# First full version: group norm, multi-query attention and factored 3×3 convolution per image, on five hand-synchronised engines with split-float32r matmuls

A Trainium2 kernel in raw Bass, reviewed for correctness before it was run.

## The reference

~~~python
import numpy as np
import jax
import jax.numpy as jnp
def _softmax(x, axis=-1):
    return jax.nn.softmax(x, axis=axis)
def _gelu(x):
    return jax.nn.gelu(x, approximate=True)
def _silu(x):
    return jax.nn.silu(x)
def _sigmoid(x):
    return jax.nn.sigmoid(x)
def _layernorm(x, axis=-1, eps=1e-5):
    m = jnp.mean(x, axis=axis, keepdims=True)
    v = jnp.var(x, axis=axis, keepdims=True)
    return (x - m) / jnp.sqrt(v + eps)
def _scatter_add(tgt, idx, src, axis=0):
    return tgt.at[idx].add(src)
def _segment_sum(src, seg, n):
    return jax.ops.segment_sum(src, seg, n)
kernel_name = 'mk_conv_preact_d2_conv_nchw512_ab1c07'
def setup_inputs(seed: int = 0):
    np.random.seed(seed)
    _w = jnp.asarray
    def _rec_inputs():
        import jax
        import jax.numpy as jnp
        _gk = jax.random.key(seed)
        x = -0.0002928 + 1 * jax.random.normal(jax.random.fold_in(_gk, 1), (8, 512, 32, 32), jnp.float32)
        return x
    x = _rec_inputs()
    def _L0_conv_setup():
        import jax, jax.numpy as jnp
        import numpy as np
        DIM = 512
        NUM_HEADS = 8
        KEY_DIM = 64
        VALUE_DIM = 64
        key = jax.random.key(seed)
        k1, k2, k3, k4, k5 = jax.random.split(key, 5)
        s = DIM ** (-0.5)
        x = jax.random.normal(k1, (8, DIM, 32, 32), dtype=jnp.float32)
        query_proj = jax.random.normal(k2, (NUM_HEADS, KEY_DIM, DIM), dtype=jnp.float32) * s
        key_proj = jax.random.normal(k3, (DIM, KEY_DIM), dtype=jnp.float32) * s
        value_proj = jax.random.normal(k4, (DIM, VALUE_DIM), dtype=jnp.float32) * s
        out_proj = jax.random.normal(k5, (DIM, NUM_HEADS, VALUE_DIM), dtype=jnp.float32) * s
        return {'x': x, 'query_proj': query_proj, 'key_proj': key_proj, 'value_proj': value_proj, 'out_proj': out_proj}
    _L0_conv_all = _L0_conv_setup()
    _L0_conv_in = {k: v for k, v in _L0_conv_all.items() if k in ('query_proj', 'key_proj', 'value_proj', 'out_proj', )}
    del _L0_conv_all
    def _L1_conv_setup():
        import jax, jax.numpy as jnp
        import numpy as np
        key = jax.random.key(seed)
        k1, k2, k3, k4, k5 = jax.random.split(key, 5)
        B, Cin, H, W = (64, 512, 28, 28)
        Cout, Rout, Rin, KH, KW = (512, 128, 128, 3, 3)
        scale = 0.05
        return {'x': jax.random.normal(k1, (B, Cin, H, W), dtype=jnp.float32), 'first_factor': jax.random.normal(k2, (Rin, Cin), dtype=jnp.float32) * scale, 'core_tensor': jax.random.normal(k3, (Rout, Rin, KH, KW), dtype=jnp.float32) * scale, 'last_factor': jax.random.normal(k4, (Cout, Rout), dtype=jnp.float32) * scale, 'bias': jax.random.normal(k5, (Cout,), dtype=jnp.float32) * scale}
    _L1_conv_all = _L1_conv_setup()
    _L1_conv_in = {k: v for k, v in _L1_conv_all.items() if k in ('first_factor', 'core_tensor', 'last_factor', 'bias', )}
    del _L1_conv_all
    return {
        "x": x,
        "L0_conv_query_proj": _L0_conv_in["query_proj"],
        "L0_conv_key_proj": _L0_conv_in["key_proj"],
        "L0_conv_value_proj": _L0_conv_in["value_proj"],
        "L0_conv_out_proj": _L0_conv_in["out_proj"],
        "L1_conv_first_factor": _L1_conv_in["first_factor"],
        "L1_conv_core_tensor": _L1_conv_in["core_tensor"],
        "L1_conv_last_factor": _L1_conv_in["last_factor"],
        "L1_conv_bias": _L1_conv_in["bias"],
    }
def reference(x, L0_conv_query_proj, L0_conv_key_proj, L0_conv_value_proj, L0_conv_out_proj, L1_conv_first_factor, L1_conv_core_tensor, L1_conv_last_factor, L1_conv_bias):
    import jax
    import jax.numpy as jnp
    def _L0_conv_ref(x, query_proj, key_proj, value_proj, out_proj):
        import jax, jax.numpy as jnp
        import numpy as np
        DIM = 512
        NUM_HEADS = 8
        KEY_DIM = 64
        VALUE_DIM = 64
        s = x.shape
        B, C = (s[0], s[1])
        rx = x.reshape(B, C, -1).transpose(0, 2, 1)
        q = jnp.einsum('bnd,hkd->bnhk', rx, query_proj)
        k = jnp.einsum('bmd,dk->bmk', rx, key_proj)
        attn = jax.nn.softmax(jnp.einsum('bnhk,bmk->bnhm', q, k), axis=-1)
        v = jnp.einsum('bmd,dv->bmv', rx, value_proj)
        o = jnp.einsum('bnhm,bmv->bnhv', attn, v)
        result = jnp.einsum('bnhv,dhv->bnd', o, out_proj)
        return result.reshape(s)
    def _L1_conv_ref(x, first_factor, core_tensor, last_factor, bias):
        import jax, jax.numpy as jnp
        import numpy as np
        weight = jnp.einsum('pqhw,op,qi->oihw', core_tensor, last_factor, first_factor)
        out = jax.lax.conv_general_dilated(x, weight, window_strides=(1, 1), padding=((1, 1), (1, 1)), lhs_dilation=(1, 1), rhs_dilation=(1, 1), dimension_numbers=('NCHW', 'OIHW', 'NCHW'), feature_group_count=1)
        return out + bias[None, :, None, None]
    def _gn(v, G=32, eps=1e-5):
        B_, C_, H_, W_ = v.shape
        g = v.reshape(B_, G, C_ // G, H_, W_)
        m = jnp.mean(g, axis=(2, 3, 4), keepdims=True)
        s = jnp.var(g, axis=(2, 3, 4), keepdims=True)
        return ((g - m) / jnp.sqrt(s + eps)).reshape(v.shape)
    def _ln_c(v, eps=1e-6):
        m = jnp.mean(v, axis=1, keepdims=True)
        s = jnp.var(v, axis=1, keepdims=True)
        return (v - m) / jnp.sqrt(s + eps)
    def _ln_t(v, eps=1e-5):
        m = jnp.mean(v, axis=-1, keepdims=True)
        s = jnp.var(v, axis=-1, keepdims=True)
        return (v - m) / jnp.sqrt(s + eps)
    def _to_tokens(v):
        B_, C_, H_, W_ = v.shape
        return v.reshape(B_, C_, H_ * W_).transpose(0, 2, 1)
    def _from_tokens(t, like):
        B_, C_, H_, W_ = like.shape
        return t.transpose(0, 2, 1).reshape(B_, C_, H_, W_)
    x = x + _L0_conv_ref(_gn(x), L0_conv_query_proj, L0_conv_key_proj, L0_conv_value_proj, L0_conv_out_proj)
    x = x + _L1_conv_ref(_gn(x), L1_conv_first_factor, L1_conv_core_tensor, L1_conv_last_factor, L1_conv_bias)
    return x
_drawn_inputs = setup_inputs
def setup_inputs(seed=0):
    import zlib
    import numpy as np
    out = dict(_drawn_inputs(seed))
    spreads = {}
    factors = {}
    for name, (base, spread) in spreads.items():
        noise = np.random.default_rng([zlib.crc32(name.encode()), seed]).standard_normal(out[name].shape)
        drawn = base * np.exp(spread * noise) if base else spread * noise
        out[name] = jnp.asarray(drawn.astype(out[name].dtype))
    for name, factor in factors.items():
        out[name] = (out[name] * factor).astype(out[name].dtype)
    return out
~~~

## The kernel

A first version; none has passed the check yet.

The kernel keeps one image's activations on chip and runs both residual layers on it before storing it, looping over eight images with cumulative semaphores. Every large product outside the scores and their approximate maxima is made from rounded float32r high parts and residual low parts in three passes, so fast matmuls keep nearly float32 accuracy; the scores take the same three part products in two matmuls. Attention is pipelined over 16 sub-blocks (head × token half): approximate row maxima are computed one block ahead and folded into the score matmul as a 65th contraction row, and the softmax sums come from ones columns beside V. The convolution runs as first factor, nine shifted core taps on a zero-padded image, then last factor plus bias.

~~~python
from contextlib import ExitStack
import concourse.bass as bass
from concourse import mybir
F32 = mybir.dt.float32
F32R = mybir.dt.float32r
ALU = mybir.AluOpType
ACT = mybir.ActivationFunctionType
AX = mybir.AxisListType
P = 128
HALF = 512
def build_program(nc, x, query_proj, key_proj, value_proj, out_proj, first_factor, core_tensor, last_factor,
                  bias, out):
    BATCH, C, HGT, WID = x.shape
    N = HGT * WID
    HEADS, KD, _ = query_proj.shape
    VD = value_proj.shape[1]
    RANK = core_tensor.shape[0]
    TAPS = core_tensor.shape[2] * core_tensor.shape[3]
    KW = core_tensor.shape[3]
    CT = C // P
    PAIRS = HEADS // 2
    HALVES = N // HALF
    GROUP = C // 32
    assert KD == 64 and VD == 64 and RANK == P and HALVES == 2 and WID == 32 and HEADS * KD == C
    UNITS = PAIRS * HALVES
    SUBS = 2 * UNITS
    MT = N // P
    STEPS = MT // 2
    G = SUBS * STEPS
    QT = HALF // P
    LAG = 2
    PARTS = 2 * HALVES
    PADW, PADH = WID + 2, HGT + 2
    ROWS = HALF // WID
    def on_pool(g, i):
        return g % 2 == 1 and i == 1
    def lows_by_pool(g):
        return (g + 1) // 2
    def lows_by_dve(g):
        return 2 * (g + 1) - lows_by_pool(g)
    ctx = ExitStack()
    with ctx:
        def sb(name, shape, dt=F32):
            return ctx.enter_context(nc.sbuf_tensor(name, shape, dt))
        def sem(name):
            return ctx.enter_context(nc.semaphore(name))
        x1 = sb("x1", [P, CT, N])
        xh, xl = sb("xh", [P, CT, N], F32R), sb("xl", [P, CT, N], F32R)
        qa = sb("qa", [P, 2, 2, HALF], F32R)
        qb = sb("qb", [P, 2, 2, HALF], F32R)
        ka, kb = sb("ka", [P, N], F32R), sb("kb", [P, N], F32R)
        v1, v2 = sb("v1", [P, MT, P], F32R), sb("v2", [P, MT, P], F32R)
        pf = sb("pf", [P, 2, N])
        ph, pl = sb("ph", [P, 2, N], F32R), sb("pl", [P, 2, N], F32R)
        oth, otl = sb("oth", [P, CT, N], F32R), sb("otl", [P, CT, N], F32R)
        osum = sb("osum", [P, 2, HALF])
        rbc = sb("rbc", [64, 2, HALF])
        onorm = sb("onorm", [P, HALF])
        wqh, wql = sb("wqh", [P, CT, C], F32R), sb("wql", [P, CT, C], F32R)
        woh, wol = sb("woh", [P, CT, C], F32R), sb("wol", [P, CT, C], F32R)
        wkh, wkl = sb("wkh", [P, CT, P], F32R), sb("wkl", [P, CT, P], F32R)
        w1h, w1l = sb("w1h", [P, CT, P], F32R), sb("w1l", [P, CT, P], F32R)
        w2h, w2l = sb("w2h", [P, TAPS, P], F32R), sb("w2l", [P, TAPS, P], F32R)
        w3h, w3l = sb("w3h", [P, C], F32R), sb("w3l", [P, C], F32R)
        ident = sb("ident", [P, P])
        avg = sb("avg", [P, P])
        bias_raw, bias_col = sb("bias_raw", [CT, P]), sb("bias_col", [P, CT])
        stats = sb("stats", [P, CT, PARTS, 3])
        dmean, dsq, spread = (sb(n, [P, CT, PARTS]) for n in ("dmean", "dsq", "spread"))
        msum, gmean, vsum = (sb(n, [P, CT]) for n in ("msum", "gmean", "vsum"))
        gvar, rstd, neg_half = (sb(n, [P, CT]) for n in ("gvar", "rstd", "neg_half"))
        nmax2 = sb("nmax2", [P, QT, 2])
        nmax = sb("nmax", [P, 2, QT], F32R)
        sumt, rect = sb("sumt", [P, 2, QT]), sb("rect", [P, 2, QT])
        yh = ph[:].rearrange("p a b -> p (a b)")[:, 0:PADH * PADW].rearrange("p (r w) -> p r w", w=PADW)
        yl = pl[:].rearrange("p a b -> p (a b)")[:, 0:PADH * PADW].rearrange("p (r w) -> p r w", w=PADW)
        zh = qa[:, 0, :, :].rearrange("p a b -> p (a b)")
        zl = qb[:, 0, :, :].rearrange("p a b -> p (a b)")
        wq_raw = x1[:, 0:2, :].rearrange("p a b -> p (a b)").rearrange("p (t n) -> p t n", t=CT)
        wo_raw = x1[:, 2:4, :].rearrange("p a b -> p (a b)").rearrange("p (t n) -> p t n", t=CT)
        core_raw = pf[:].rearrange("p a b -> p (a b)")[:, 0:P * TAPS].rearrange("p (q t) -> p q t", t=TAPS)
        first_raw = osum[:, 0, :]
        kv_raw = osum[:, 1, :].rearrange("p (t n) -> p t n", t=CT)
        last_raw = onorm[:].rearrange("p (t n) -> p t n", t=CT)
        bounce = nc.dram_tensor("bounce", [2, HALF], F32, kind="Internal").ap()
        st = ctx.enter_context(nc.psum_tensor("st", [P, 2, 2, HALF], F32))
        ob = ctx.enter_context(nc.psum_tensor("ob", [P, 2, HALF], F32))
        ring = ctx.enter_context(nc.psum_tensor("ring", [P, 2, HALF], F32))
        st_bank = [st[:, 0, 0, :], st[:, 0, 1, :], st[:, 1, 0, :], st[:, 1, 1, :]]
        kv_turned = st[:, 1, :, :].rearrange("p a b -> p (a b)").rearrange("p (m n) -> p m n", n=P)
        weights_loaded, bias_loaded = sem("weights_loaded"), sem("bias_loaded")
        consts_ready = sem("consts_ready")
        wt_turned, wt_hi, wt_lo = sem("wt_turned"), sem("wt_hi"), sem("wt_lo")
        x_loaded = sem("x_loaded")
        stat_done, msum_done, vsum_done = sem("stat_done"), sem("msum_done"), sem("vsum_done")
        mean_made, mean_kept, dev_done, sq_done, spread_done = (
            sem(n) for n in ("mean_made", "mean_kept", "dev_done", "sq_done", "spread_done"))
        var_made, var_kept, rstd_done = sem("var_made"), sem("var_kept"), sem("rstd_done")
        norm_done, norm_hi, norm_lo = sem("norm_done"), sem("norm_hi"), sem("norm_lo")
        kv_made, kv_hi, kv_lo = sem("kv_made"), sem("kv_hi"), sem("kv_lo")
        v_turned, v_hi, v_lo = sem("v_turned"), sem("v_hi"), sem("v_lo")
        ring_made, max_read = sem("ring_made"), sem("max_read")
        q_hi, q_lo = sem("q_hi"), sem("q_lo")
        max_done, max_row = sem("max_done"), sem("max_row")
        st_made, exp_full, exp_hi = sem("st_made"), sem("exp_full"), sem("exp_hi")
        low_dve, low_pool = sem("low_dve"), sem("low_pool")
        av_made, o_kept = sem("av_made"), sem("o_kept")
        sums_turned, rec_done = sem("sums_turned"), sem("rec_done")
        rec_stored, rec_spread = sem("rec_stored"), sem("rec_spread")
        o_norm, o_hi, o_lo = sem("o_norm"), sem("o_hi"), sem("o_lo")
        op_made, x1_done = sem("op_made"), sem("x1_done")
        y_zeroed = sem("y_zeroed")
        y_made, y_hi, y_lo = sem("y_made"), sem("y_hi"), sem("y_lo")
        z_made, z_hi, z_lo = sem("z_made"), sem("z_hi"), sem("z_lo")
        last_made, last_done = sem("last_made"), sem("last_done")
        out_stored = sem("out_stored")
        ring_items = [("queries", 0)] + [("max", 0, n) for n in range(2 * QT)]
        for s in range(SUBS):
            if s + 1 < SUBS:
                ring_items += [("max", s + 1, n) for n in range(2 * QT)]
            if s % 2 == 0 and s // 2 + 1 < UNITS:
                ring_items.append(("queries", s // 2 + 1))
        RING = len(ring_items)
        MAXES = 2 * QT * SUBS
        place = {item: n for n, item in enumerate(ring_items)}
        TILES = CT * HALVES
        def three_pass(pe, bank, hi_lo_pairs):
            last = None
            for n, (wh, wl, ah, al) in enumerate(hi_lo_pairs):
                pe.matmul(bank, wh, ah, start=(n == 0), stop=False)
                pe.matmul(bank, wl, ah, start=False, stop=False)
                last = pe.matmul(bank, wh, al, start=False, stop=(n == len(hi_lo_pairs) - 1))
            return last
        def unit_slot(t, u):
            pair, j = u // HALVES, u % HALVES
            return t[:, pair, :].rearrange("p (r c) -> p r c", r=2)[:, :, j * (HALF // 2):(j + 1) * (HALF // 2)]
        turns = []
        for c in range(CT):
            turns.append(([wq_raw[:, t, c * P:(c + 1) * P] for t in range(CT)], wqh[:, c, :], wql[:, c, :]))
        for c in range(CT):
            turns.append(([wo_raw[:, t, c * P:(c + 1) * P] for t in range(CT)], woh[:, c, :], wol[:, c, :]))
        turns.append(([first_raw[:, c * P:(c + 1) * P] for c in range(CT)],
                      w1h[:].rearrange("p a b -> p (a b)"), w1l[:].rearrange("p a b -> p (a b)")))
        for t0 in range(0, TAPS, 4):
            t1 = min(t0 + 4, TAPS)
            turns.append(([core_raw[:, :, t] for t in range(t0, t1)],
                          w2h[:, t0:t1, :].rearrange("p a b -> p (a b)"),
                          w2l[:, t0:t1, :].rearrange("p a b -> p (a b)")))
        turns.append(([last_raw[:, t, :] for t in range(CT)], w3h[:], w3l[:]))
        N_LOADS = 7
        block = ctx.enter_context(nc.Block())
        @block.sync
        def _(sp):
            sp.dma_start(wq_raw, query_proj.rearrange("h k d -> (h k) d").rearrange("(t p) d -> p t d", p=P)
                         ).then_inc(weights_loaded, 16)
            sp.dma_start(wo_raw, out_proj.rearrange("d h v -> d (h v)").rearrange("(t p) n -> p t n", p=P)
                         ).then_inc(weights_loaded, 16)
            sp.dma_start(kv_raw[:, :, 0:KD], key_proj.rearrange("(t p) k -> p t k", p=P)).then_inc(weights_loaded, 16)
            sp.dma_start(kv_raw[:, :, KD:P], value_proj.rearrange("(t p) k -> p t k", p=P)
                         ).then_inc(weights_loaded, 16)
            sp.dma_start(first_raw, first_factor).then_inc(weights_loaded, 16)
            sp.dma_start(core_raw, core_tensor.rearrange("p q a b -> p q (a b)")).then_inc(weights_loaded, 16)
            sp.dma_start(last_raw, last_factor.rearrange("(t p) r -> p t r", p=P)).then_inc(weights_loaded, 16)
            sp.dma_start(bias_raw[:], bias.rearrange("(t p) -> t p", p=P)).then_inc(bias_loaded, 16)
            sp.wait_ge(wt_hi, len(turns) + 1)
            sp.wait_ge(wt_lo, len(turns) + 1)
            with sp.Fori(0, BATCH) as b:
                sp.wait_ge(out_stored, b * (CT * 16))
                sp.dma_start(x1[:].rearrange("p t (o n) -> p o t n", o=1),
                             x[bass.ds(b, 1)].rearrange("o (t p) h w -> p o t (h w)", p=P)
                             ).then_inc(x_loaded, 16)
                def max_to_row(s):
                    sp.wait_ge(max_done, b * SUBS + s + 1)
                    sp.dma_start(qb[64:65, (s // 2) % 2, s % 2, :].bitcast(F32), nmax[:, s % 2, :].bitcast(F32)).then_inc(max_row, 16)
                max_to_row(0)
                for s in range(SUBS + 1):
                    if s + 1 < SUBS:
                        max_to_row(s + 1)
                    if s >= 1:
                        r = (s - 1) % 2
                        sp.wait_ge(o_kept, b * SUBS + s)
                        sp.dma_start(sumt[:, r, :], osum[64:65, r, :]).then_inc(sums_turned, 16)
                        sp.wait_ge(rec_done, b * SUBS + s)
                        sp.dma_start(bounce[r:r + 1, :].rearrange("o (p c) -> (o p) c", c=QT), rect[:, r, :]
                                     ).then_inc(rec_stored, 16)
                        sp.wait_ge(rec_stored, (b * SUBS + s) * 16)
                        sp.dma_start(rbc[:, r, :], bounce[r:r + 1, :].to_broadcast([64, HALF])
                                     ).then_inc(rec_spread, 16)
                for c in range(CT):
                    sp.wait_ge(last_done, b * TILES + 2 * (c + 1))
                    sp.dma_start(out[bass.ds(b, 1), c * P:(c + 1) * P].rearrange("o p h w -> p o (h w)"),
                                 x1[:, c, :].rearrange("p (o n) -> p o n", o=1)).then_inc(out_stored, 16)
            sp.wait_ge(out_stored, BATCH * CT * 16)
        @block.gpsimd
        def _(pool):
            pool.memset(ident[:], 0.0).then_inc(consts_ready, 1)
            pool.memset(avg[:], 1.0 / (GROUP * PARTS)).then_inc(consts_ready, 1)
            pool.memset(neg_half[:], -0.5).then_inc(consts_ready, 1)
            pool.memset(v1[:].bitcast(F32), 1.0).then_inc(consts_ready, 1)
            pool.memset(v2[:].bitcast(F32), 0.0).then_inc(consts_ready, 1)
            pool.memset(kb[:].bitcast(F32), 1.0).then_inc(consts_ready, 1)
            pool.wait_ge(consts_ready, 6)
            pool.affine_select(out=ident[:], in_=ident[:], compare_op=ALU.not_equal, fill=1.0, base=0,
                               pattern=[[-1, P]], channel_multiplier=1).then_inc(consts_ready, 1)
            blocks = avg[:].rearrange("p (g j) -> p g j", j=GROUP)
            pool.affine_select(out=blocks, in_=blocks, compare_op=ALU.is_ge, fill=0.0, base=0,
                               pattern=[[-GROUP, P // GROUP], [0, GROUP]], channel_multiplier=1
                               ).then_inc(consts_ready, 1)
            pool.wait_ge(consts_ready, 8)
            pool.affine_select(out=blocks, in_=blocks, compare_op=ALU.is_ge, fill=0.0, base=GROUP - 1,
                               pattern=[[GROUP, P // GROUP], [0, GROUP]], channel_multiplier=-1
                               ).then_inc(consts_ready, 1)
            with pool.Fori(0, BATCH) as b:
                def inverse_sqrt(n):
                    pool.wait_ge(var_kept, b * 2 + n + 1)
                    pool.tensor_tensor(rstd[:], gvar[:], neg_half[:], ALU.pow).then_inc(rstd_done, 1)
                inverse_sqrt(0)
                for g in range(G):
                    for i in range(2):
                        if on_pool(g, i):
                            pool.wait_ge(exp_full, b * G + g + 1)
                            pool.wait_ge(exp_hi, b * G + g + 1)
                            if g >= 2:
                                pool.wait_ge(av_made, b * G + g - 1)
                            cols = slice(i * HALF, (i + 1) * HALF)
                            pool.tensor_tensor(pl[:, g % 2, cols], pf[:, g % 2, cols],
                                               ph[:, g % 2, cols].bitcast(F32), ALU.subtract).then_inc(low_pool, 1)
                inverse_sqrt(1)
        @block.scalar
        def _(act):
            def hi(dst, src, s):
                act.activation(dst, src, ACT.Copy).then_inc(s, 1)
            act.wait_ge(weights_loaded, N_LOADS * 16)
            hi(wkh[:], kv_raw, wt_hi)
            for n, (src, dh, dl) in enumerate(turns):
                act.wait_ge(wt_turned, n + 1)
                hi(dh, st_bank[n % 4][:, 0:len(src) * P], wt_hi)
            act.wait_ge(consts_ready, 9)
            with act.Fori(0, BATCH) as b:
                def norm_high(n, dst):
                    for c in range(CT):
                        act.wait_ge(norm_done, b * 2 * CT + n * CT + c + 1)
                        hi(dst[:, c, :], pf[:, c % 2, :], norm_hi)
                def query_high(u):
                    n = place["queries", u]
                    act.wait_ge(ring_made, b * RING + n + 1)
                    for a in range(2):
                        src = ring[a * 64:a * 64 + 64, n % 2, :]
                        hi(qa[0:64, u % 2, a, :], src, q_hi)
                        hi(qa[64:128, u % 2, a, :], src, q_hi)
                norm_high(0, xh)
                for j in range(HALVES):
                    act.wait_ge(kv_made, b * HALVES + j + 1)
                    cols = slice(j * HALF, (j + 1) * HALF)
                    hi(ka[0:64, cols], ob[0:64, j, :], kv_hi)
                    hi(kb[0:64, cols], ob[0:64, j, :], kv_hi)
                    act.wait_ge(norm_lo, b * 2 * CT + CT)
                    hi(pf[:, 0, cols], ob[:, j, :], kv_hi)
                act.wait_ge(v_turned, b + 1)
                hi(v1[:, :, 0:64], kv_turned[:, :, KD:P], v_hi)
                query_high(0)
                for s in range(SUBS + 3):
                    for k in range(STEPS):
                        g = s * STEPS + k
                        if s < SUBS:
                            act.wait_ge(st_made, b * G + g + 1)
                            if g >= 2:
                                act.wait_ge(low_dve, b * lows_by_dve(G - 1) + lows_by_dve(g - 2))
                                if lows_by_pool(g - 2):
                                    act.wait_ge(low_pool, b * lows_by_pool(G - 1) + lows_by_pool(g - 2))
                            scores = st[:, g % 2, :, :].rearrange("p a b -> p (a b)")
                            act.activation(pf[:, g % 2, :], scores, ACT.Exp).then_inc(exp_full, 1)
                            if g >= 2:
                                act.wait_ge(av_made, b * G + g - 1)
                            act.activation(ph[:, g % 2, :], scores, ACT.Exp).then_inc(exp_hi, 1)
                        if s < SUBS and k == 2 and s % 2 == 0 and s // 2 + 1 < UNITS:
                            query_high(s // 2 + 1)
                        if k == 2 and 1 <= s <= SUBS:
                            act.wait_ge(av_made, b * G + s * STEPS)
                            if s >= 3:
                                act.wait_ge(o_norm, b * SUBS + s - 2)
                            hi(osum[:, (s - 1) % 2, :], ob[:, (s - 1) % 2, :], o_kept)
                        if k == 3 and s >= 3 and s % 2 == 1 and s - 2 < SUBS:
                            u = (s - 2) // 2
                            act.wait_ge(o_norm, b * SUBS + 2 * (u + 1))
                            hi(unit_slot(oth, u), onorm[:].rearrange("p (r c) -> p r c", r=2), o_hi)
                norm_high(1, oth)
                for j in range(HALVES):
                    act.wait_ge(y_made, b * HALVES + j + 1)
                    act.wait_ge(y_zeroed, b * 4 + 4)
                    hi(yh[:, 1 + ROWS * j:1 + ROWS * (j + 1), 1:1 + WID],
                       ob[:, j, :].rearrange("p (r w) -> p r w", w=WID), y_hi)
                for j in range(HALVES):
                    act.wait_ge(z_made, b * HALVES + j + 1)
                    hi(zh[:, j * HALF:(j + 1) * HALF], ring[:, j, :], z_hi)
        def unit_slot(t, u):
            pair, j = u // HALVES, u % HALVES
            return t[:, pair, :].rearrange("p (r c) -> p r c", r=2)[:, :, j * (HALF // 2):(j + 1) * (HALF // 2)]
        @block.tensor
        def _(pe):
            pe.wait_ge(weights_loaded, N_LOADS * 16)
            pe.wait_ge(consts_ready, 9)
            for n, (src, dh, dl) in enumerate(turns):
                if n >= 4:
                    pe.wait_ge(wt_lo, n - 4 + 2)
                for t, tile in enumerate(src):
                    mm = pe.transpose(st_bank[n % 4][:, t * P:(t + 1) * P], tile, ident[:])
                mm.then_inc(wt_turned, 1)
            pe.wait_ge(bias_loaded, 16)
            pe.transpose(ring[:, 0, 0:CT], bias_raw[:], ident[0:CT, 0:CT]).then_inc(wt_turned, 1)
            pe.wait_ge(wt_lo, len(turns) + 2)
            with pe.Fori(0, BATCH) as b:
                def group_average(n):
                    pe.wait_ge(msum_done, b * 2 + n + 1)
                    if n == 1:
                        pe.wait_ge(x1_done, (b + 1) * TILES)
                    pe.matmul(st_bank[0][:, 0:CT], avg[:], msum[:], start=True, stop=True).then_inc(mean_made, 1)
                    pe.wait_ge(spread_done, b * 2 + n + 1)
                    pe.matmul(st_bank[1][:, 0:CT * PARTS], avg[:], spread[:].rearrange("p c q -> p (c q)"), start=True, stop=True).then_inc(var_made, 1)
                def ring_bank_free(n):
                    if n >= 2 and ring_items[n - 2][0] == "queries":
                        pe.wait_ge(q_lo, b * 2 * UNITS + 2 * (ring_items[n - 2][1] + 1))
                    elif n >= 2:
                        _, s, tile = ring_items[n - 2]
                        pe.wait_ge(max_read, b * MAXES + 2 * QT * s + tile + 1)
                def queries(u):
                    n = place["queries", u]
                    ring_bank_free(n)
                    pair, cols = u // HALVES, slice((u % HALVES) * HALF, (u % HALVES + 1) * HALF)
                    three_pass(pe, ring[:, n % 2, :],
                               [(wqh[:, c, pair * P:(pair + 1) * P], wql[:, c, pair * P:(pair + 1) * P],
                                 xh[:, c, cols], xl[:, c, cols]) for c in range(CT)]).then_inc(ring_made, 1)
                def max_scores(s, n):
                    r = place["max", s, n]
                    ring_bank_free(r)
                    if n == 0:
                        pe.wait_ge(q_hi, b * 4 * UNITS + 4 * (s // 2 + 1))
                    tile, j = n // 2, n % 2
                    pe.matmul(ring[:, r % 2, :], qa[:, (s // 2) % 2, s % 2, tile::QT],
                              ka[:, j * HALF:(j + 1) * HALF], start=True, stop=True).then_inc(ring_made, 1)
                def scores(g, i):
                    s, m = g // STEPS, 2 * (g % STEPS) + i
                    slot = (slice(None), (s // 2) % 2, s % 2, slice(None))
                    if i == 0 and g >= 2:
                        pe.wait_ge(exp_hi, b * G + g - 1)
                    bank = st[:, g % 2, i, :]
                    pe.matmul(bank, ka[:, m * P:(m + 1) * P], qa[slot], start=True, stop=False)
                    if i == 0 and g % STEPS == 0:
                        pe.wait_ge(q_lo, b * 2 * UNITS + 2 * (s // 2 + 1))
                        pe.wait_ge(max_row, (b * SUBS + s + 1) * 16)
                    mm = pe.matmul(bank, kb[0:65, m * P:(m + 1) * P], qb[0:65, (s // 2) % 2, s % 2, :],
                                   start=False, stop=True)
                    if i == 1:
                        mm.then_inc(st_made, 1)
                def outputs(g, i):
                    s, m = g // STEPS, 2 * (g % STEPS) + i
                    bank, cols = ob[:, s % 2, :], slice(i * HALF, (i + 1) * HALF)
                    if i == 0:
                        pe.wait_ge(exp_hi, b * G + g + 1)
                        if g % STEPS == 0 and s >= 2:
                            pe.wait_ge(o_kept, b * SUBS + s - 1)
                    pe.matmul(bank, v1[:, m, :], ph[:, g % 2, cols], start=(m == 0), stop=False)
                    pe.matmul(bank, v2[:, m, :], ph[:, g % 2, cols], start=False, stop=False)
                    if i == 0:
                        pe.wait_ge(low_dve, b * lows_by_dve(G - 1) + lows_by_dve(g))
                        if lows_by_pool(g):
                            pe.wait_ge(low_pool, b * lows_by_pool(G - 1) + lows_by_pool(g))
                    mm = pe.matmul(bank, v1[:, m, :], pl[:, g % 2, cols], start=False, stop=(m == MT - 1))
                    if i == 1:
                        mm.then_inc(av_made, 1)
                group_average(0)
                pe.wait_ge(norm_lo, b * 2 * CT + CT)
                for j in range(HALVES):
                    cols = slice(j * HALF, (j + 1) * HALF)
                    three_pass(pe, ob[:, j, :], [(wkh[:, c, :], wkl[:, c, :], xh[:, c, cols], xl[:, c, cols])
                                                 for c in range(CT)]).then_inc(kv_made, 1)
                queries(0)
                pe.wait_ge(kv_hi, b * 6 + 6)
                for m in range(MT):
                    mm = pe.transpose(kv_turned[:, m, :], pf[:, 0, m * P:(m + 1) * P], ident[:])
                mm.then_inc(v_turned, 1)
                pe.wait_ge(kv_lo, b * 2 + 2)
                for n in range(2 * QT):
                    max_scores(0, n)
                pe.wait_ge(v_lo, b + 1)
                for g in range(G + LAG):
                    s, k = g // STEPS, g % STEPS
                    ahead = g < G and s + 1 < SUBS and k < 2
                    for i in range(2):
                        if g < G:
                            scores(g, i)
                        if ahead:
                            max_scores(s + 1, 4 * k + i)
                    for i in range(2):
                        if g >= LAG:
                            outputs(g - LAG, i)
                        if ahead:
                            max_scores(s + 1, 4 * k + 2 + i)
                    if g < G and k == 2 and s % 2 == 0 and s // 2 + 1 < UNITS:
                        queries(s // 2 + 1)
                pe.wait_ge(o_lo, (b + 1) * UNITS)
                pe.wait_ge(exp_hi, (b + 1) * G)
                for n in range(TILES):
                    c, r = n // 2, n % 2
                    if n >= 4:
                        pe.wait_ge(x1_done, b * TILES + n - 3)
                    tok = slice(r * HALF + c * P, r * HALF + (c + 1) * P)
                    three_pass(pe, st_bank[n % 4], [(oth[:, p, tok], otl[:, p, tok], woh[:, p, :], wol[:, p, :])
                                                    for p in range(PAIRS)]).then_inc(op_made, 1)
                group_average(1)
                for j in range(HALVES):
                    cols = slice(j * HALF, (j + 1) * HALF)
                    for c in range(CT):
                        if j == 0:
                            pe.wait_ge(norm_lo, b * 2 * CT + CT + c + 1)
                        pe.matmul(ob[:, j, :], w1h[:, c, :], oth[:, c, cols], start=(c == 0), stop=False)
                        pe.matmul(ob[:, j, :], w1l[:, c, :], oth[:, c, cols], start=False, stop=False)
                        mm = pe.matmul(ob[:, j, :], w1h[:, c, :], otl[:, c, cols], start=False, stop=(c == CT - 1))
                    mm.then_inc(y_made, 1)
                pe.wait_ge(y_lo, b * 2 + 2)
                for j in range(HALVES):
                    def window(y, t):
                        return y[:, ROWS * j + t // KW:ROWS * j + t // KW + ROWS, t % KW:t % KW + WID]
                    three_pass(pe, ring[:, j, :], [(w2h[:, t, :], w2l[:, t, :], window(yh, t), window(yl, t))
                                                   for t in range(TAPS)]).then_inc(z_made, 1)
                for n in range(TILES):
                    c, j = n // 2, n % 2
                    if n < 2:
                        pe.wait_ge(z_lo, b * 2 + n + 1)
                    if n >= 4:
                        pe.wait_ge(last_done, b * TILES + n - 3)
                    cols = slice(j * HALF, (j + 1) * HALF)
                    three_pass(pe, st_bank[n % 4], [(w3h[:, c * P:(c + 1) * P], w3l[:, c * P:(c + 1) * P],
                                                     zh[:, cols], zl[:, cols])]).then_inc(last_made, 1)
                pe.wait_ge(last_done, (b + 1) * TILES)
        @block.vector
        def _(dve):
            def lo(dst, full, high, s):
                return dve.tensor_tensor(dst, full, high.bitcast(F32), ALU.subtract).then_inc(s, 1)
            dve.wait_ge(wt_hi, 1)
            lo(wkl[:], kv_raw, wkh[:], wt_lo)
            for n, (src, dh, dl) in enumerate(turns):
                dve.wait_ge(wt_hi, n + 2)
                lo(dl, st_bank[n % 4][:, 0:len(src) * P], dh, wt_lo)
            dve.wait_ge(wt_turned, len(turns) + 1)
            dve.tensor_copy(bias_col[:], ring[:, 0, 0:CT]).then_inc(wt_lo, 1)
            with dve.Fori(0, BATCH) as b:
                def statistics(n, c):
                    for j in range(HALVES):
                        dve.bn_stats(stats[:, c, 2 * j:2 * j + 2, :].rearrange("p a b -> p (a b)"), x1[:, c, j * HALF:(j + 1) * HALF]).then_inc(stat_done, 1)
                def normalise(n, dh, dl, eps=1e-5):
                    dve.wait_ge(stat_done, b * 4 * CT + (n + 1) * 2 * CT)
                    dve.tensor_reduce(msum[:], stats[:, :, :, 1], AX.X, ALU.add).then_inc(msum_done, 1)
                    dve.wait_ge(mean_made, b * 2 + n + 1)
                    dve.tensor_copy(gmean[:], st_bank[0][:, 0:CT]).then_inc(mean_kept, 1)
                    dve.wait_ge(mean_kept, b * 2 + n + 1)
                    for q in range(PARTS):
                        dve.tensor_tensor(dmean[:, :, q], stats[:, :, q, 1], gmean[:], ALU.subtract
                                          ).then_inc(dev_done, 1)
                    dve.wait_ge(dev_done, (b * 2 + n + 1) * PARTS)
                    dve.tensor_tensor(dsq[:], dmean[:], dmean[:], ALU.mult).then_inc(sq_done, 1)
                    dve.wait_ge(sq_done, b * 2 + n + 1)
                    dve.scalar_tensor_tensor(spread[:], dsq[:], float(N // PARTS), stats[:, :, :, 2],
                                             ALU.mult, ALU.add).then_inc(spread_done, 1)
                    dve.wait_ge(var_made, b * 2 + n + 1)
                    dve.tensor_reduce(vsum[:], st_bank[1][:, 0:CT * PARTS].rearrange("p (c q) -> p c q", q=PARTS),
                                      AX.X, ALU.add).then_inc(vsum_done, 1)
                    dve.wait_ge(vsum_done, b * 2 + n + 1)
                    dve.tensor_scalar(gvar[:], vsum[:], float(PARTS) / N, eps, ALU.mult, ALU.add
                                      ).then_inc(var_kept, 1)
                    dve.wait_ge(rstd_done, b * 2 + n + 1)
                    for c in range(CT + 1):
                        if c < CT:
                            if c >= 2:
                                dve.wait_ge(norm_lo, b * 2 * CT + n * CT + c - 1)
                            dve.tensor_scalar(pf[:, c % 2, :], x1[:, c, :], gmean[:, c:c + 1], rstd[:, c:c + 1],
                                              ALU.subtract, ALU.mult).then_inc(norm_done, 1)
                        if c >= 1:
                            dve.wait_ge(norm_hi, b * 2 * CT + n * CT + c)
                            lo(dl[:, c - 1, :], pf[:, (c - 1) % 2, :], dh[:, c - 1, :], norm_lo)
                def query_low(u):
                    n = place["queries", u]
                    dve.wait_ge(q_hi, b * 4 * UNITS + 4 * (u + 1))
                    for a in range(2):
                        rows = slice(a * 64, a * 64 + 64)
                        lo(qb[0:64, u % 2, a, :], ring[rows, n % 2, :], qa[rows, u % 2, a, :], q_lo)
                def reduce_max(s, n):
                    r = place["max", s, n]
                    dve.wait_ge(ring_made, b * RING + r + 1)
                    if n == 0 and s >= 1:
                        dve.wait_ge(max_done, b * SUBS + s)
                    dve.tensor_reduce(nmax2[:, n // 2, n % 2:n % 2 + 1], ring[:, r % 2, :], AX.X, ALU.max,
                                      negate=True).then_inc(max_read, 1)
                def join_max(s):
                    dve.wait_ge(max_read, b * MAXES + 2 * QT * (s + 1))
                    if s >= 2:
                        dve.wait_ge(max_row, (b * SUBS + s - 1) * 16)
                    dve.tensor_reduce(nmax[:, s % 2, :], nmax2[:], AX.X, ALU.min).then_inc(max_done, 1)
                def low(g, i):
                    if i == 0:
                        dve.wait_ge(exp_full, b * G + g + 1)
                        dve.wait_ge(exp_hi, b * G + g + 1)
                        if g >= 2:
                            dve.wait_ge(av_made, b * G + g - 1)
                    if not on_pool(g, i):
                        cols = slice(i * HALF, (i + 1) * HALF)
                        lo(pl[:, g % 2, cols], pf[:, g % 2, cols], ph[:, g % 2, cols], low_dve)
                dve.wait_ge(x_loaded, (b + 1) * 16)
                for c in range(CT):
                    statistics(0, c)
                normalise(0, xh, xl)
                for j in range(HALVES):
                    cols = slice(j * HALF, (j + 1) * HALF)
                    dve.wait_ge(kv_hi, b * 6 + 3 * (j + 1))
                    lo(ka[64:128, cols], ob[0:64, j, :], ka[0:64, cols], kv_lo)
                dve.wait_ge(v_hi, b + 1)
                lo(v2[:, :, 0:64], kv_turned[:, :, KD:P], v1[:, :, 0:64], v_lo)
                query_low(0)
                for n in range(2 * QT):
                    reduce_max(0, n)
                join_max(0)
                for s in range(SUBS + 3):
                    for k in range(STEPS):
                        g = s * STEPS + k
                        ahead = s + 1 < SUBS and k < 2
                        for i in range(2):
                            if ahead:
                                reduce_max(s + 1, 4 * k + 2 * i)
                                reduce_max(s + 1, 4 * k + 2 * i + 1)
                            if 1 <= g <= G:
                                low(g - 1, i)
                        if ahead and k == 1:
                            join_max(s + 1)
                        if k == 3 and s < SUBS and s % 2 == 0 and s // 2 + 1 < UNITS:
                            query_low(s // 2 + 1)
                        if k == 2 and 2 <= s < SUBS + 2:
                            t = s - 2
                            rows = slice((t % 2) * 64, (t % 2) * 64 + 64)
                            dve.wait_ge(rec_spread, (b * SUBS + t + 1) * 16)
                            if t % 2 == 0 and t >= 2:
                                dve.wait_ge(o_hi, b * UNITS + t // 2)
                                dve.wait_ge(o_lo, b * UNITS + t // 2)
                            dve.tensor_tensor(onorm[rows, :].rearrange("p (r c) -> p c r", r=2),
                                              osum[0:64, t % 2, :].rearrange("p (c r) -> p c r", r=2),
                                              rbc[:, t % 2, :].rearrange("p (c r) -> p c r", r=2),
                                              ALU.mult).then_inc(o_norm, 1)
                        if k == 3 and 1 <= s <= SUBS:
                            t = s - 1
                            dve.wait_ge(sums_turned, (b * SUBS + t + 1) * 16)
                            if t >= 2:
                                dve.wait_ge(rec_stored, (b * SUBS + t - 1) * 16)
                            dve.reciprocal(rect[:, t % 2, :], sumt[:, t % 2, :]).then_inc(rec_done, 1)
                        if k == 0 and s >= 4 and s % 2 == 0 and (s - 4) // 2 < UNITS:
                            u = (s - 4) // 2
                            dve.wait_ge(o_hi, b * UNITS + u + 1)
                            dve.tensor_tensor(unit_slot(otl, u), onorm[:].rearrange("p (r c) -> p r c", r=2),
                                              unit_slot(oth, u).bitcast(F32), ALU.subtract).then_inc(o_lo, 1)
                dve.wait_ge(av_made, (b + 1) * G)
                for y in (yh, yl):
                    dve.memset(y[:, 0::PADH - 1, :].bitcast(F32), 0.0).then_inc(y_zeroed, 1)
                    dve.memset(y[:, 1:PADH - 1, 0::PADW - 1].bitcast(F32), 0.0).then_inc(y_zeroed, 1)
                for n in range(TILES):
                    c, r = n // 2, n % 2
                    dve.wait_ge(op_made, b * TILES + n + 1)
                    cols = slice(r * HALF, (r + 1) * HALF)
                    dve.tensor_tensor(x1[:, c, cols], st_bank[n % 4], x1[:, c, cols], ALU.add).then_inc(x1_done, 1)
                    if r == 1:
                        dve.wait_ge(x1_done, b * TILES + n + 1)
                        statistics(1, c)
                normalise(1, oth, otl)
                for j in range(HALVES):
                    dve.wait_ge(y_hi, b * HALVES + j + 1)
                    rows = (slice(None), slice(1 + ROWS * j, 1 + ROWS * (j + 1)), slice(1, 1 + WID))
                    lo(yl[rows], ob[:, j, :].rearrange("p (r w) -> p r w", w=WID), yh[rows], y_lo)
                for j in range(HALVES):
                    cols = slice(j * HALF, (j + 1) * HALF)
                    dve.wait_ge(z_hi, b * HALVES + j + 1)
                    lo(zl[:, cols], ring[:, j, :], zh[:, cols], z_lo)
                for n in range(TILES):
                    c, cols = n // 2, slice((n % 2) * HALF, (n % 2 + 1) * HALF)
                    dve.wait_ge(last_made, b * TILES + n + 1)
                    dve.scalar_tensor_tensor(x1[:, c, cols], st_bank[n % 4], bias_col[:, c:c + 1], x1[:, c, cols],
                                             ALU.add, ALU.add).then_inc(last_done, 1)
_INS = ["x", "L0_conv_query_proj", "L0_conv_key_proj", "L0_conv_value_proj", "L0_conv_out_proj",
        "L1_conv_first_factor", "L1_conv_core_tensor", "L1_conv_last_factor", "L1_conv_bias"]
def kernel(**inputs):
    import numpy as _np
    import concourse.bacc as _bacc
    from concourse.bass_utils import run_bass_kernel_spmd as _run
    nc = _bacc.Bacc("TRN2", target_bir_lowering=False, num_devices=1)
    arrays, args = {}, []
    for name in _INS:
        a = _np.ascontiguousarray(inputs[name])
        arrays[f"in_{name}"] = a
        args.append(nc.dram_tensor(f"in_{name}", a.shape, mybir.dt.from_np(a.dtype), kind="ExternalInput").ap())
    args.append(nc.dram_tensor("out_x", arrays["in_x"].shape, F32, kind="ExternalOutput").ap())
    build_program(nc, *args)
    return _run(nc, [arrays], core_ids=[0]).results[0]["out_x"]
~~~

## The check

The check is the build for the chip, then a run in the instruction-level simulator with its race detector on. The run must end, and the outputs must be finite and agree with the reference within bounds. The ways it can end:

A. it passes
B. a data race: two accesses to the same memory (SBUF, PSUM or DRAM) that nothing orders, a PSUM bank conflict among them
C. a semaphore race: a wait that different increments can meet, or an increment or clear that is not ordered with a wait and can change what the wait sees
D. deadlock or hang: instructions wait on each other for ever, whether the build finds the cycle, the simulator stops, or the run times out
E. NaN or inf turns up in an output or on the way
F. wrong values: finite, but they differ from the reference by more than the check allows
G. a read of memory that was never written or still holds another tile's data, or an access out of bounds
H. the build refuses the kernel: no space, an operand or instruction that the hardware rules do not allow, or a check of the builder such as low-precision accumulation
I. the chip stops the program with an error

## The review, before the run

**Space.** SBUF comes to about 206,000 bytes per partition, against about 208 KiB (212,992) usable. PSUM is 4 + 2 + 2 = 8 banks. About 59 semaphores are used.

**Prologue.** There are 13 turns. `wt_lo` is n+2 after turn n, so `pe.wait_ge(wt_lo, n - 4 + 2)` frees the right bank. All seven loads are awaited at 112. SP waits for 14 on `wt_hi` and `wt_lo` before overwriting the weights staged in `x1`. Safe.

**Group norm.** `avg` is 1/64 on 16-channel blocks. `spread` is 256·dev² plus the count-times-variance field, and PARTS/N rescales the sum to SS/16384. Each DVE read of its own result has a wait (among them `stat_done`, `mean_kept`, `dev_done`, `sq_done`, `vsum_done`). `pf` is reused after `norm_lo` c−1. Safe.

**Ring.** There are 136 items per image. PE issue order matches `ring_items`: maxima at k=0,1, queries at k=2. Bank reuse waits on `q_lo` or `max_read` of item n−2, with 16 and 128 increments per image. Safe.

**Scores and exp.**
- PE rewrites `st[:, g%2]` after `exp_hi` of g−2.
- ACT rewrites `pf` after both low counters of g−2, and `ph` after `av_made` g−1, which itself follows the lows.
- `lows_by_pool(63)` is 32 and `lows_by_dve(63)` is 96, matching the increments per image.
- Pool and DVE use separate semaphores, so neither can meet the other's wait.

**`qa`/`qb` reuse.** `query_high(u)` follows `st_made` for a step of sub 2u−2, so unit u−2 has been read. Row 64 is rewritten only after `max_done`, which follows later PE work. Safe.

**Shared DMA semaphores.** `max_to_row(s+1)` needs maxima that PE issues after `scores(4s)` has waited on `max_row` for s, so two row transfers never overlap. `rec_done` for t+1 comes after DVE has observed `rec_spread` for t. `bounce`, `rbc`, `rect` and `sumt` follow the same chain. `out_stored` is awaited only at full multiples of 64.

**Deadlock.** SP in trip s needs `join_max(s+1)` (DVE k=1), then `o_kept` (ACT k=2), then `rec_done` (DVE k=3), always in that order. PE needs row s+1 only in the next sub. The tail closes: `low(63)` at s=16, k=0; last `o_norm` at s=17, k=2; `o_hi` at s=17, k=3; `o_lo` at s=18, k=0. No cycle found.

**Banks.** ACT reads `ob[(s-1)%2]` while PE writes the other. DVE reads `kv_turned`, the Y banks and the Z banks only after ACT's high copy. `group_average(1)` waits for all `x1_done`. The last PE wait guards the next image.

**Layouts.**
- The reference reshapes [n, d] straight to NCHW, so token 2c+r is channel c, half r. `unit_slot`, `onorm` and `tok` agree.
- Max tiles take tokens 4p+tile, so `nmax` flattens to token order, as do `sumt` and `bounce`.
- Tap windows and padding match, and borders are zeroed for both `yh` and `yl` before use.

**Numerics.** The maximum omits q_lo and is rounded, but one shift serves numerator and sum. The dropped lo·lo terms are tiny. `gvar` includes eps, so the power is finite.

**Engine rules.** No VectorE instruction has two PSUM inputs or two SBUF inputs in different quadrants. Pool never touches PSUM. The Trainium skill's DMA page makes any float32r destination a cast that only GpSimd's queue can do; the row transfer avoids this with `.bitcast(F32)` on both sides.

**Least trusted.** The weakest place is operand acceptance around `qb[64:65, ...]`:
- a [128, 4] source goes to a [1, 512] row;
- float32r matmul operands are filled by plain float32 memset and DMA views;
- the reduction that writes `nmax` outputs float32r;
- the matmul into `ring[:, j, :]` takes a 16×32 window against a flat 512-column output;
- Pool evaluates `ALU.pow`.

No line of code proves the builder accepts these. None looks wrong in value.

A 58%, B 8%, C 3%, D 5%, E 2%, F 5%, G 2%, H 16%, I 1%.

Forecast: A

## The result

The version passed the check.

## Why

The check passed, so build, race detector and comparison all accepted this text. No earlier try or ablation is shown; the slips below are not run.

**Low-part pipeline.** At trip g the tensor engine multiplies step g−2, because `LAG = 2`. Its wait on `lows_by_dve(g)` for that step is met by the vector engine's previous trip, so maxima still to be issued in this trip cannot block it. With a lag of 1, trip g=1 would stop. In code order the tensor engine stands at `outputs(0, 0)`, before it issues maximum 6 of the next sub-block. The vector engine stands at `reduce_max` for maximum 6, before `low(0, 1)`. Each then waits for the other.

**Counts.** A step has two low halves, and the Pool engine takes one of them on odd steps. Over 64 steps that gives 32 Pool and 96 vector increments. These equal `lows_by_pool(G - 1)` and `lows_by_dve(G - 1)`, the per-image bases. A change in `on_pool` alone that alters those counts would leave some waits too early or never met.

**Row of maxima.** `qb` row 64 is filled by DMA, and the tensor engine waits on `pe.wait_ge(max_row, (b * SUBS + s + 1) * 16)` before reading it. Maxima for sub-block s+1 are issued after that wait, so two row transfers never share the semaphore in flight. `.bitcast(F32)` on both sides keeps the transfer a plain copy; the Trainium skill's page "DMA: Bandwidth & Descriptors" counts a float32r destination as a cast, which this queue cannot do.

**Reciprocal bounce.** The write to `bounce` and its broadcast read are on one queue, which does not order them. `sp.wait_ge(rec_stored, (b * SUBS + s) * 16)` does. Without it the read could take old bytes.

**Overlays.**
- `yh` and `yl` lie over `ph` and `pl`; `dve.wait_ge(av_made, (b + 1) * G)` precedes the border memsets, and the scalar engine waits for `y_zeroed`.
- `zh` and `zl` lie over slot 0 of `qa` and `qb`, row 64 included. They are written after `z_made`, which follows every score matmul. The next image refills the row after `max_done`, which follows this image's last matmuls.
- Bank 1 pair of `st` holds `kv_turned`; `pe.wait_ge(v_lo, b + 1)` precedes the scores.

**Layout.** Token 2c+r of half j must become channel 256j+c, spatial half r. The `(c r)` to `(r c)` view into `onorm`, then `unit_slot`, gives exactly that, and `tok` selects 128 channels of one half. Row p of `nmax` holds tokens 4p to 4p+3, matching `tile::QT`. Plain token slices there would run but attach maxima to wrong tokens.

**Numerics.** Of the four products of high and low parts, the three passes drop one, low×low. The rounded shift enters numerator and sum alike, and the sum comes from the ones columns of `v1` with zeros in `v2`.

**Not settled.** The pass does not show how much of the error bound was used, nor which waits are redundant. On operand acceptance it shows that the builder took the strided operands, the float32r reduction output and `ALU.pow`.

## On a chip

No chip run is shown. The simulator pass leaves open whether the chip's float32r rounding, its activation-table `Exp` and Pool's `ALU.pow` give the same margins; the Trainium skill's page "ScalarE: Activation LUTs" measures `exp` up to 165 ULP off for inputs in [1,2), and nothing shown covers the other two. Timing-dependent faults, such as a PSUM collision, are excluded only as far as the race detector's run and the semaphore orders traced in the code reach.

## The review in hindsight

The forecast was right. What decided it was working the pipeline out with numbers: 32 and 96 low increments, 136 ring items with matching issue order, the tail through s=18, and the argument that two row transfers never share `max_row` in flight. The layout line that sends token 2c+r to channel c, half r closed a likely source of wrong values.

There is one real gap. The review treats rewriting of `qa` and `qb` only inside the attention loop and says "Row 64 is rewritten only after `max_done`". `zl = qb[:, 0, :, :]` also covers row 64, and the vector engine writes it late in each image under `z_hi`. That write is safe, because `z_made` follows every score matmul and the next image's row transfer follows `max_done`, but the review did not say so.

The doubts listed under operand acceptance, with 16% on H, were fair: no printed line settles them, and it took the check to do so.

## What to carry to other kernels

In a hand-synchronised pipeline, place each engine's waits in code order per trip and, where a wait within the same trip would lead back to the consumer, check that the consumer's lag puts its producer in an earlier trip. When work is split between two engines, give each its own semaphore and derive both counts from the same rule that splits the work. A DMA that reads what another DMA wrote is not ordered after it by sharing one queue; a wait on the full count orders it. For every view laid over an older buffer, list the whole extent it covers and find the waits that follow its last reader and its last writer.
